# A change to a kernel

A Trainium2 kernel in raw Bass. Each change is traced through the code before it is run; then its result is given, and at the end why.

## The inputs

From the reference program:

~~~python
kernel_name = 'mk_adaln_attn_ffn_d2_seqx_r8_dee0a3'
~~~

The reference program's inputs, by name, type and shape:

~~~text
x: float32 [32, 32, 512]
cond_512: float32 [32, 64]
L0_cond_weights: float32 [4, 32, 32, 3]
L0_cond_biases: float32 [4, 32]
L0_cond_mod_w: float32 [4, 32, 64]
L0_cond_mod_b: float32 [4, 32]
L0_attn_Wqkv: float32 [6144, 512]
L0_attn_Wo: float32 [512, 4096]
L0_cond2_weights: float32 [4, 32, 32, 3]
L0_cond2_biases: float32 [4, 32]
L0_cond2_mod_w: float32 [4, 32, 64]
L0_cond2_mod_b: float32 [4, 32]
L0_ffn_weight: float32 [512, 512]
L0_ffn_lora_A: float32 [8, 512, 16]
L0_ffn_lora_B: float32 [8, 16, 512]
L0_ffn_gw1: float32 [32, 512]
L0_ffn_gb1: float32 [32]
L0_ffn_ln_gamma: float32 [32]
L0_ffn_ln_beta: float32 [32]
L0_ffn_gw2: float32 [8, 32]
L0_ffn_gb2: float32 [8]
L1_cond_weights: float32 [4, 32, 32, 3]
L1_cond_biases: float32 [4, 32]
L1_cond_mod_w: float32 [4, 32, 64]
L1_cond_mod_b: float32 [4, 32]
L1_attn_wq_a: float32 [128, 512]
L1_attn_q_a_ln_w: float32 [128]
L1_attn_wq_b: float32 [4096, 128]
L1_attn_wkv_a: float32 [96, 512]
L1_attn_kv_a_ln_w: float32 [32]
L1_attn_wkv_b: float32 [6144, 32]
L1_attn_wo: float32 [512, 4096]
L1_cond2_weights: float32 [4, 32, 32, 3]
L1_cond2_biases: float32 [4, 32]
L1_cond2_mod_w: float32 [4, 32, 64]
L1_cond2_mod_b: float32 [4, 32]
L1_ffn_W_base: float32 [512, 512]
L1_ffn_b_base: float32 [512]
L1_ffn_W_router: float32 [8, 512]
L1_ffn_A: float32 [8, 16, 512]
L1_ffn_B: float32 [8, 512, 16]
~~~

## The kernel

This version passes the check below. Parts that the changes do not touch are left out, as marked.

~~~python
import math
from contextlib import ExitStack
import numpy as np
import concourse.bass as bass
from concourse import mybir
F32 = mybir.dt.float32
F32R = mybir.dt.float32r
ACT = mybir.ActivationFunctionType
ALU = mybir.AluOpType
AX = mybir.AxisListType
B, C, L = 32, 32, 512
P = 128
R = P // C
# ... lines 14 to 16 left out
TOK = B * C
# ... lines 18 to 25 left out
GQ = NH // NKV
# ... lines 27 to 97 left out
    return np.repeat(np.eye(R, dtype=np.float32), C, 0)
# ... lines 99 to 132 left out
        self.eng, self.sem, self.n = eng, sem, 0
# ... lines 134 to 138 left out
    def link(self, ins):
        self.mark(ins)
        self.wait()
def build(nc, a, out):
    ctx = ExitStack()
    with ctx:
# ... lines 145 to 152 left out
        def sem(name):
            return ctx.enter_context(nc.semaphore(name))
# ... lines 155 to 187 left out
            def take(self, *shape, parts=P):
                n = int(np.prod(shape))
                v = arena[0:parts, self.at:self.at + n]
                self.at += n
                assert self.at <= ARENA, self.at
                if len(shape) == 1:
                    return v
                names = "abcd"[:len(shape)]
                return v.rearrange(f"p ({' '.join(names)}) -> p {' '.join(names)}", **dict(zip(names, shape)))
# ... lines 197 to 199 left out
            def take(self, *shape):
                n = int(np.prod(shape))
                v = spare[:, self.at:self.at + n]
                self.at += n
                assert self.at <= NSPARE, self.at
                names = "abcd"[:len(shape)]
                return v.rearrange(f"p ({' '.join(names)}) -> p {' '.join(names)}", **dict(zip(names, shape)))
# ... lines 207 to 338 left out
        wo1_last = att1.take(GQ, R * P)
        WQL_AT = att1.at
        att1.take(2, GQ, 4 * LAT)
        wcomb = att1.take(8, R, P)
        QA_AT = att1.at
        att1.take(TOK)
        keys_t = att1.take(TOK)
        class Wide(Region):
            def take(self, *shape):
                n = int(np.prod(shape))
                v = wide[:, self.at:self.at + n]
                self.at += n
                assert self.at <= NWIDE, self.at
                if len(shape) == 1:
                    return v
                names = "abcd"[:len(shape)]
                return v.rearrange(f"p ({' '.join(names)}) -> p {' '.join(names)}", **dict(zip(names, shape)))
        beside = Wide()
        a1_ln = beside.take(1, 1 + LAT)
        rope1r = beside.take(2, LAT)
        rope1c = beside.take(C)
        stat1 = beside.take(2, 2, 16)
        rms = beside.take(4, NTILE)
        values1 = beside.take(NTILE, LAT)
        assert beside.at <= 2 * NFWD * C
        q1_odd = beside.take(GQ, TOK)
        flat = beside.take(2, 16, C)
        q_lat = beside.take(GQ, TOK)
        q1 = [att1.take(GQ, TOK), q1_odd]
        qa_hi = rounded("qa_hi", [P, TOK], "arena", QA_AT)
        qa_lo = rounded("qa_lo", [P, TOK], "w_l0", 8 * TOK)
        wql_hi = rounded("wql_hi", [P, 2, GQ, 4 * LAT], "arena", WQL_AT)
        wql_lo = rounded("wql_lo", [P, 2, GQ, 4 * LAT], "xt", 3 * TOK)
        wq_hi = rounded("wq_hi", [P, NH // GQ, GQ * 2 * ROT], "w_l0", sp0.at)
        wq_lo = rounded("wq_lo", [P, NH // GQ, GQ * 2 * ROT], "arena", 0)
        kernel_parts[3][2] = q1_odd.rearrange("p g n -> p (g n)")
        stage1 = acts[:, 0:R * WPART]
        assert R * WPART + GQ * R * P <= NACT
        rows_dram = nc.dram_tensor("kernel_rows", (NET, KERNEL_ROWS, C, SPAN), F32).ap()
        edge_dram = nc.dram_tensor("edge_tokens", (2, 2, R * TOK), F32).ap()
# ... lines 379 to 385 stand in the diff
        w_nope = made[:, 0:2048].rearrange("p (a b) -> p a b", a=16)
        w_kb = made[:, 2048:3072].rearrange("p (a b) -> p a b", a=16)
        w_v = made[:, 3072:4096].rearrange("p (a b) -> p a b", a=NH)
        APPLY = (4, 5, 0)
        EDGE = (6, 7), (2, 3)
        COMPOSE = 6
        TURN = [6, 7]
        HEADS = 4
        HEADS1 = (5, 0)
        OUT1 = (6, 7, 4, 3, 1, 2, 5, 0)
        s_mod = sem("modulation_loaded")
        s_modb = sem("modulation_biases_loaded")
        s_taps = sem("taps_loaded")
        s_factor = sem("tap_factors_loaded")
        s_inscale = sem("input_scales_copied")
        s_setup = sem("setup_loaded")
        s_stream = [sem(f"stream_pair{i}_loaded") for i in range(NGROUP // 2)]
        s_const = sem("constants_made")
        s_style = sem("style_product_done")
        s_sq = sem("squared_scales_ready")
        s_demod = sem("demod_sums_done")
        s_sqrt = sem("demod_roots_ready")
        s_scales = sem("scales_ready")
        s_wblk = [sem(f"net{n}_edge_blocks_ready") for n in range(NET)]
        s_wrep = [sem("net0_replicated_taps_loaded"), sem("replicated_taps_loaded")]
        s_fscale = sem("first_row_scales_ready")
        s_hzero = sem("kernel_zeros_made")
        s_wst0 = [sem(f"l0_first_weights{r}_loaded") for r in range(R)]
        s_wturn = sem("turned_taps_ready")
        s_up = sem("upsampling_taps_ready")
        s_adj = sem("adjoint_blocks_placed")
        s_firsts = sem("first_blocks_ready")
        s_gen0 = sem("net0_first_rows_ready")
        s_gen = sem("first_rows_ready")
        s_cmp = sem("kernel_tile_done")
        s_cev = sem("kernel_tile_scaled")
        s_est = [sem(f"net{n}_kernel_rows_stored") for n in range(NET)]
        s_kern = [sem(f"net{n}_kernel_loaded") for n in range(NET)]
        s_level = sem("level_product_done")
# ... lines 425 to 433 left out
        s_apply = sem("applied_group_done")
# ... lines 435 to 440 left out
        pool_steps = sem("pool_steps")
        s_out = sem("outputs_written")
        s_const_loaded = sem("tables_loaded")
        s_zero = sem("zeros_made")
        s_wst = sem("l0_weights_loaded")
        s_whi = sem("l0_weights_rounded")
        s_wlo = sem("l0_weights_split")
        s_again = sem("stream_loaded_again")
        s_qkv = sem("l0_kq_tile_done")
        s_vt = sem("l0_value_tile_done")
        s_rot = sem("l0_rotary_products_done")
        s_rope = sem("l0_rotary_sum_done")
        s_v = sem("l0_values_copied")
        s_score = sem("l0_scores_done")
        s_pull = sem("scores_turned")
        s_masked = sem("scores_masked")
        s_max = sem("row_maxima_ready")
        s_shift = sem("scores_shifted")
        s_exp = sem("exponentials_ready")
        s_recip = sem("row_sums_inverted")
        s_prob = sem("probabilities_ready")
        s_pt = sem("probabilities_turned")
        s_pv = sem("l0_pv_done")
        s_hhi = sem("l0_heads_rounded")
        s_head = sem("l0_heads_split")
        s_proj = sem("l0_projection_done")
        s_fresh = sem("l0_fresh_added")
        s_fw = [sem(f"ffn{n}_weights_loaded") for n in range(2)]
        s_nat = [sem(f"ffn{n}_token_products_done") for n in range(2)]
        s_natc = [sem(f"ffn{n}_token_products_copied") for n in range(2)]
        s_gact = [sem(f"ffn{n}_gate_scalar_steps") for n in range(2)]
        s_gate = [sem(f"ffn{n}_gate_waiting_for_scalar") for n in range(2)]
        s_both = sem("choices_ready")
        s_count = sem("choices_counted")
        s_lora = [sem(f"ffn{n}_lora_weighted") for n in range(2)]
        s_lturn = [sem(f"ffn{n}_lora_turned") for n in range(2)]
        s_lcopy = [sem(f"ffn{n}_lora_copied") for n in range(2)]
        s_ffn = [sem(f"ffn{n}_output_tile_done") for n in range(2)]
        s_fact = [sem(f"ffn{n}_act_copied") for n in range(2)]
        s_fdve = [sem(f"ffn{n}_dve_copied") for n in range(2)]
        s1_w = sem("l1_arena_weights_loaded")
        s1_wm = sem("l1_factor_weights_loaded")
        s1_wo = [sem(f"l1_wo{p}_loaded") for p in range(3)]
        s1_nat = sem("l1_projection_bank_done")
        s1_natc = sem("l1_projection_copied")
        s1_sq = sem("l1_square_sums_ready")
        s1_root = sem("l1_roots_ready")
        s1_qn = sem("l1_queries_normalised")
        s1_kn = sem("l1_keys_ready")
        s1_turn = sem("l1_turned")
        s1_turnc = sem("l1_turned_copied")
        s1_wq = sem("l1_absorbed_query_done")
        s1_wqc = sem("l1_absorbed_query_copied")
        s1_wc = sem("l1_absorbed_output_done")
        s1_wcc = sem("l1_absorbed_output_copied")
        s1_zero = sem("l1_zeros_made")
        s1_whi = sem("l1_query_weights_rounded")
        s1_wlo = sem("l1_query_weights_split")
        s1_qlo = sem("l1_query_inputs_split")
        s1_wqlo = sem("l1_absorbed_query_split")
        s1_q = sem("l1_query_tile_done")
        s1_shift = sem("l1_scores_shifted_by_dve")
        s1_l = sem("l1_latent_query_tile_done")
        s1_lat = sem("l1_latent_queries_copied")
        s1_rot = sem("l1_rotary_products_done")
        s1_pv = sem("l1_pv_done")
        s1_head = sem("l1_heads_copied")
        s1_flat = sem("l1_probabilities_flat")
        s1_place = sem("l1_probabilities_placed")
        s1_out = sem("l1_output_tile_done")
        s1_oact = sem("l1_act_copied")
        s1_odve = sem("l1_dve_copied")
        s_back = [sem(f"stage{n}_turned_back") for n in range(4)]
        s_added = [sem(f"stage{n}_stream_updated") for n in range(4)]
        SOFT0 = 2 * NKV
        NCMP = 13
        def patched(net):
            return 32 + 16 * net
        block = ctx.enter_context(nc.Block())
        def tokens_of(g):
            return xt[:, :, g * P:(g + 1) * P].rearrange("t r (b c) -> t b r c", b=G)
        def tokens_hi(g):
            return xt_hi[:, :, g * P:(g + 1) * P].rearrange("t r (b c) -> t b r c", b=G)
        def tokens_lo(g):
            return xt_lo[:, g, :, :].rearrange("t r (b c) -> t b r c", b=G)
        def part(i):
            return 2 * i - 1 if i else 0
        def part_o(i):
            return min(2 * i + 2, 2 * NKV - 1)
        def wcols(i):
            return WPART if i % 2 == 0 else 5 * HD
        ring_at, ring_left = {}, []
        def ring_tile(name, left, count):
            ring_at[name] = len(ring_left) % 3
            ring_left.append((left, count))
        for k in range(10):
            ring_tile(("kq", 0, k), s_rot, k + 1)
        for v in range(4):
            ring_tile(("v", 0, v), s_v, v + 1)
        def kq_tiles(i, tiles):
            for k in tiles:
                if i < NKV:
                    ring_tile(("kq", i, k), s_rot, 10 * i + k + 1)
        for i in range(NKV):
            kq_tiles(i + 1, range(8))
            if i == NKV - 2:
                kq_tiles(i + 1, range(8, 10))
            for n in range(4):
                ring_tile(("o", i, n), s_fresh, 8 * i + n + 1)
            if i != NKV - 2:
                kq_tiles(i + 1, range(8, 10))
            for v in range(4 if i % 2 and i + 1 < NKV else 0):
                ring_tile(("v", i + 1, v), s_v, 2 * (i + 1) + v + 1)
            for n in range(4, 8):
# ... lines 555 to 561 stand in the diff
        for k in range(16):
            ring1_tile(("q", k // 8, k % 8), s1_rot, k + 1)
        for i in range(8):
            if i == 3:
                for n in range(8):
                    ring1_tile(("l", 1, n), s1_lat, 8 + n + 1)
            for k in range(8 if i + 2 < 8 else 0):
                ring1_tile(("q", i + 2, k), s1_rot, 8 * (i + 2) + k + 1)
        def latent(i):
            return xt[:, i, :] if i < R else late[:, i - R, :]
        def heads_of(i, half, j, low=False):
            h = heads_buffer(i, half)[low].rearrange("d g (m j q) -> d m g j q", m=4, j=G)
            return h[:, :, :, j, :], ps[:, HEADS + j, :].rearrange("d (m g q) -> d m g q", m=4, g=GQ)
        def conv_blocks(eng, ch, tmp, net, layer, ready):
            n, b = NBLK[layer], BLK0[layer]
            acc = wblk[:, (net + 1) % NET, b:b + n, :]
            t = tmp[:, 0:n * C].rearrange("p (n c) -> p n c", c=C)
            for k in range(TAPS):
                w = wrep[:, net * LAYER + layer, k, :].unsqueeze(1).broadcast_to([P, n, C])
                f = factor[:, k, b:b + n].unsqueeze(2).broadcast_to([P, n, C])
                ch.link(eng.tensor_tensor(acc if k == 0 else t, w, f, ALU.mult))
                if k:
                    last = eng.tensor_tensor(acc, acc, t, ALU.add)
                    if k < TAPS - 1:
                        ch.link(last)
            last.then_inc(ready, 1)
        def first_half_rows(eng, net, h, ready):
            for chunk in range(2):
                dst = first_rows[:, net % 2, chunk, h * HALF:(h + 1) * HALF].rearrange("p (b o) -> p b o", o=C)
                last = eng.tensor_tensor(dst, firsts[:, net, chunk, :].unsqueeze(1).broadcast_to([P, HB, C]),
                                         mid_scale[:, net, 2, h * HB:(h + 1) * HB].unsqueeze(2)
                                         .broadcast_to([P, HB, C]), ALU.mult)
            last.then_inc(ready, 1)
        @block.sync
        def _(sp):
            sp.dma_start(modw[:, :, :], a["modw"]).then_inc(s_mod, 16)
            sp.dma_start(style, a["style"]).then_inc(s_mod, 16)
            sp.dma_start(modb[:, :], a["modb"]).then_inc(s_modb, 16)
            sp.dma_start(factor[:, :, :], a["factor"]).then_inc(s_factor, 16)
# ... lines 601 to 698 left out
                    .then_inc(s_wst, 16)
                if i + 2 < NKV:
                    load_qkv(i + 2)
            sp.wait_ge(s_qkv, 10 * NKV)
            sp.wait_ge(s_vt, 2 * NKV)
            for i in range(2):
                pair = slice(i * HB, (i + 1) * HB)
                sp.dma_start(stream[:, pair, 1:T + 1], a["x"][:, pair, :]).then_inc(s_again, 16)
            sp.wait_ge(s_wblk[NET - 1], LAYER)
            load_kernel(1, 1)
            sp.wait_ge(s_wlo, R * part_o(NKV - 1) + GQ)
            load_levels(1)
            sp.wait_ge(s_hzero, 3)
            load_kernel(1, 0)
            sp.wait_ge(s_hzero, 4)
            load_kernel(1, 2)
            sp.wait_ge(s_proj, 8 * NKV)
            sp.dma_start(f0_in, a["f0_in"]).then_inc(s_fw[0], 16)
            sp.dma_start(f0_main, a["f0_main"]).then_inc(s_fw[0], 16)
            sp.dma_start(f0_out, a["f0_out"]).then_inc(s_fw[0], 16)
            sp.dma_start(f0_rows[:, 0, :], a["f0_rows"]).then_inc(s_fw[0], 16)
            patch(1)
            load_kernel(2, 0)
            load_kernel(2, 1)
            sp.wait_ge(s_hzero, 5)
            load_kernel(2, 2)
            load_levels(2)
            sp.dma_start(a1_in, a["a1_in"]).then_inc(s1_w, 16)
            sp.dma_start(wq1[:, :, 0:ROT], a["a1_pe"]).then_inc(s1_w, 16)
            sp.dma_start(wq1[:, :, ROT:ROT + ROT // 2], a["a1_pe"][:, :, ROT // 2:ROT]).then_inc(s1_w, 16)
            sp.dma_start(wq1[:, :, ROT + ROT // 2:2 * ROT], a["a1_pe"][:, :, 0:ROT // 2]).then_inc(s1_w, 16)
            sp.dma_start(a1_ln[:, 0, :], a["a1_ln"]).then_inc(s1_w, 16)
            sp.dma_start(rope1r, a["rope1r"]).then_inc(s1_w, 16)
            sp.dma_start(rope1c, a["rope1c"]).then_inc(s1_w, 16)
            sp.wait_ge(s_back[1], NGROUP)
            sp.dma_start(w_nope, a["a1_nope"]).then_inc(s1_wm, 16)
            sp.dma_start(w_kb, a["a1_kb"]).then_inc(s1_wm, 16)
            sp.dma_start(w_v, a["a1_v"]).then_inc(s1_wm, 16)
            for i in range(2):
# ... lines 738 to 746 stand in the diff
            sp.dma_start(f1_main, a["f1_main"]).then_inc(s_fw[1], 16)
            sp.wait_ge(s1_pv, 16)
            load_kernel(3, 1)
            sp.wait_ge(s_hzero, 6)
            load_kernel(3, 0)
            sp.wait_ge(s_hzero, 7)
            load_kernel(3, 2)
            load_levels(3)
            patch(3)
            pieces = (0, 2, 4, 6, 7, 8)
            for first, end in zip(pieces, pieces[1:]):
                samples = slice(first * G, end * G)
                sp.wait_ge(s_added[3], end)
                sp.dma_start(out[:, samples, :], stream[:, samples, 1:T + 1]).then_inc(s_out, 16)
            sp.wait_ge(s_out, 16 * (len(pieces) - 1))
        N_SETUP = 16 * 2
        @block.tensor
        def _(pe):
            pe.wait_ge(s_mod, 32)
            for nets, cols in ((slice(0, LAYER), slice(0, P)), (slice(LAYER, NET * LAYER), slice(P, NET * P))):
                pe.matmul(ps[:, 6 if cols.start == 0 else 7, cols], style, modw[:, nets, :].rearrange("p n c -> p (n c)"),
                          start=True, stop=True).then_inc(s_style, 1)
            def demod(nets, bank):
                for net in nets:
                    last = pe.matmul(ps[:, bank, net * P:(net + 1) * P], wsum4[:, net, :],
                                     ssq[:, net, :, :].rearrange("p l b -> p (l b)"), start=True, stop=True)
                last.then_inc(s_demod, 1)
            pe.wait_ge(s_sq, 1)
            demod((0,), 4)
            for _ in range(5):
                pe.matmul(ps[:, COMPOSE - 1, 0:P], ones[:, :], ones[:, :], start=True, stop=True)
            def blk(net, layer, first, count=4):
                b = BLK0[layer] + first
                return wblk[:, (net + 1) % NET, b:b + count, :].rearrange("p n c -> p (n c)")
            def adjoint(net, first, count=4):
                return adj[:, net, first:first + count, :].rearrange("p n c -> p (n c)")
            tile_n = [0]
            def kernel_bank():
                k = tile_n[0]
# ... lines 786 to 839 left out
            def apply(net, g, samples=range(G)):
# ... lines 841 to 849 left out
                if samples[-1] == G - 1:
                    last.then_inc(s_apply, 1)
# ... lines 852 to 1137 left out
                    main(5)
                    pe.wait_ge(s_lcopy[n], 2)
                    for k in range(6):
                        lora(k)
                    for k in range(6, 8):
                        main(k)
                        turn_first(net, ((s_fact[n], 2), (s_fdve[n], 2)), (2 * k - 12, 2 * k - 11))
                        lora(k)
                    return
                for k in range(3):
                    main(k)
                turn_weighted()
                main(3)
                pe.wait_ge(s_lcopy[n], 2)
                for k in range(4):
                    lora(k)
                for k in (4, 5):
                    main(k)
                    turn_first(net, ((s_fact[n], 2), (s_fdve[n], 2)), (2 * k - 8, 2 * k - 7))
                    lora(k)
                lora(6, True)
                main(6, True)
                for q in range(2):
                    last_quarter(q)
            def attention1():
                def project(m):
                    if m == 0:
                        pe.wait_ge(s1_w, 112)
                    if m % 4 == 0:
                        pe.wait_ge(s_patch[m // 4], patched(2))
                    o = ps[:, m // 2, (m % 2) * 256:(m % 2) * 256 + QA + QK1]
                    for r in range(R):
                        last = pe.matmul(o, xt[:, r, m * P:(m + 1) * P], a1_in[:, r, :],
                                         start=(r == 0), stop=(r == R - 1))
                    if m % 2:
                        last.then_inc(s1_nat, 1)
                def absorb_keys(m):
                    ins = pe.matmul(ps[:, 4 + m // 8, (m % 8) * 64:(m % 8 + 1) * 64], w_nope[:, m, :], w_kb[:, m, :],
                                    start=True, stop=True)
                    if m % 8 == 7:
                        ins.then_inc(s1_wq, 1)
                def absorb_output(i):
                    pe.wait_ge(s1_wo[i % 3], 16 * (i // 3 + 1))
                    if i >= 2:
# ... lines 1182 to 1193 stand in the diff
                    absorb_output(i)
                pe.wait_ge(s1_natc, 4)
                pe.wait_ge(s1_qn, 1)
                for m in range(NTILE):
                    last = pe.transpose(ps[:, m // 4, (m % 4) * P:(m % 4 + 1) * P], nat1[:, m, 0:QA], ident[:, :])
                    if m % 4 == 3:
                        last.then_inc(s1_turn, 1)
                pe.wait_ge(s1_kn, 1)
                for m in range(NTILE):
                    last = pe.transpose(ps[:, 2 + m // 4, (m % 4) * P:(m % 4 + 1) * P], keys_n[:, m, :], ident[:, :])
                    if m % 4 == 3:
                        last.then_inc(s1_turn, 1)
                pe.wait_ge(s1_wqc, 2)
                pe.wait_ge(s1_wqlo, 2)
                for m in range(NTILE):
                    last = pe.transpose(ps[:, 4 + m // 4, (m % 4) * P:(m % 4 + 1) * P],
                                        lat_n[:, m].rearrange("p k l -> p (k l)"), ident[:, :])
                    if m % 4 == 3:
                        last.then_inc(s1_turn, 1)
                ring_n = [0]
                def ring(name):
                    n = ring_n[0]
                    ring_n[0] = n + 1
                    if n >= 4:
                        left, count = ring1_left[n - 4]
                        pe.wait_ge(left, count)
                    return ring1_at[name]
                def three(bank, high, low, half):
                    x_hi, x_lo = (x[:, half * HALF:(half + 1) * HALF] for x in (qa_hi, qa_lo))
                    pe.matmul(ps[:, bank, :], high, x_hi, start=True, stop=False)
                    pe.matmul(ps[:, bank, :], high, x_lo, start=False, stop=False)
                    return pe.matmul(ps[:, bank, :], low, x_hi, start=False, stop=True)
                def queries(i, tiles):
                    for k in tiles:
                        bank = ring(("q", i, k))
                        g, half = k // 2, k % 2
                        cols = slice(g * 2 * ROT, (g + 1) * 2 * ROT)
                        if k == 0:
                            pe.wait_ge(s1_wlo, i + 1)
                        three(bank, wq_hi[:, i, cols], wq_lo[:, i, cols], half).then_inc(s1_q, 1)
                def latent_queries(four):
# ... lines 1235 to 1243 stand in the diff
                        if i:
                            pe.wait_ge(s_pull, SOFT0 + 2 * (i - 1) + t + 1)
                        for m in range(4):
                            for j in range(G):
                                b = (4 * t + m) * G + j
                                pe.matmul(ps[32 * j:32 * j + 32, 3 + t, m * P:(m + 1) * P],
                                          keys_t[:, b * C:(b + 1) * C], q1[i % 2][:, :, b * C:(b + 1) * C],
                                          start=(m == 0), stop=True, skip_group_check=True)
                        for m in range(4):
                            for j in range(G):
                                b = (4 * t + m) * G + j
                                last = pe.matmul(ps[32 * j:32 * j + 32, 3 + t, m * P:(m + 1) * P],
                                                 keys_l[rows, b * C:(b + 1) * C], q_lat[rows, :, b * C:(b + 1) * C],
                                                 **ADD)
                        last.then_inc(s_score, 1)
                def pv(i):
                    for half in range(2):
                        pe.wait_ge(s1_place, 2 * i + half + 1)
                        if i:
                            pe.wait_ge(s1_head, 2 * i + half - 1)
                        for m in range(4):
                            q = 4 * half + m
                            for g in range(GQ):
                                last = pe.matmul(ps[32 * g:32 * g + 32, HEADS1[half], m * P:(m + 1) * P],
# ... lines 1268 to 1275 stand in the diff
                    for i in groups:
                        last = pe.matmul(ps[:, OUT1[n], :], wcomb[:, i, r_out, :],
                                         latent(i)[:, half * HALF:(half + 1) * HALF], start=(i == 0), stop=(i == 7))
                    return last
                latent_queries(0)
                queries(0, range(8))
                queries(1, range(8))
                scores(0)
                for i in range(8):
                    if i == 3:
                        latent_queries(1)
                    if i + 2 < 8:
                        queries(i + 2, range(5))
                    if i == 6:
                        pe.wait_ge(s1_rot, 64)
                        pe.wait_ge(s1_lat, 16)
                        pe.wait_ge(s1_head, 10)
                    if i >= 6:
                        out_tile(i - 6, range(5))
                    if i:
                        pv(i - 1)
                    if i + 2 < 8:
                        queries(i + 2, range(5, 8))
                    if i + 1 < 8:
                        scores(i + 1)
                pe.wait_ge(s_pull, SOFT0 + 16)
                pe.wait_ge(s1_head, 14)
                for n in range(6):
                    if n == 3:
                        pv(7)
                    out_tile(n, range(0 if n >= 2 else 5, 7))
                pe.wait_ge(s1_head, 16)
                for n in range(7):
                    out_tile(n, range(7, 8) if n < 6 else range(8)).then_inc(s1_out, 1)
                turn_first(2, ((s1_oact, 2), (s1_odve, 2)), (0, 1))
                out_tile(7, range(4))
                turn_first(2, (), (2, 3))
                out_tile(7, range(4, 8)).then_inc(s1_out, 1)
            attention0()
# ... lines 1315 to 1324 left out
        def _(act):
# ... lines 1326 to 1456 left out
                    act.activation(nat[:, 2 * q:2 * q + 2, 0:width],
                                   ps[:, q, :].rearrange("p (a b) -> p a b", a=2)[:, :, 0:width],
                                   ACT.Copy).then_inc(s_natc[n], 1)
                act.wait_ge(s_gate[n], 1)
                if n == 0:
                    act.activation(col[:, 1, :], col[:, 1, :], ACT.Sqrt, bias=rms_eps[:, 1:2],
                                   scale=1.0 / NGATE).then_inc(s_gact[n], 1)
                    act.wait_ge(s_gate[n], 2)
                    act.activation(col[:, 4, :], col[:, 4, :], ACT.Exp).then_inc(s_gact[n], 1)
                else:
                    act.activation(vote[:, 0], vote[:, 0], ACT.Exp).then_inc(s_gact[n], 1)
                for q in range(2):
                    act.wait_ge(s_lturn[n], q + 1)
                    act.activation(lora_t[:, q * HALF:(q + 1) * HALF], ps[:, 2 + q, :], ACT.Copy)\
                        .then_inc(s_lcopy[n], 1)
                for k in range(0, 8, 2):
                    half, r_out = k // 4, k % 4
                    act.wait_ge(s_ffn[n], k + 1)
                    act.activation(fresh[:, half * 16:half * 16 + 16, r_out, :],
                                   ps[:, FFN_BANK[k], :].rearrange("p (b c) -> p b c", c=C),
                                   ACT.Identity, bias=f1_bias[:, 0, r_out:r_out + 1] if n else 0.0)\
                        .then_inc(s_fact[n], 1)
                if n:
                    act.wait_ge(s_ffn[n], 9)
                    act.activation(fresh[:, 24:32, R - 1, :],
                                   ps[:, FFN_BANK[4], 0:HALF // 2].rearrange("p (b c) -> p b c", c=C),
                                   ACT.Identity, bias=f1_bias[:, 0, R - 1:R]).then_inc(s_fact[n], 1)
            def attention1():
                def copy_projection(q):
                    act.wait_ge(s1_nat, q + 1)
                    act.activation(nat1[:, 2 * q:2 * q + 2, :],
                                   ps[:, q, :].rearrange("p (a b) -> p a b", a=2)[:, :, 0:QA + QK1],
                                   ACT.Copy).then_inc(s1_natc, 1)
                def copy_query_weights(q):
                    act.wait_ge(s1_wq, q + 1)
                    act.activation(wql_hi[:, q].rearrange("p g (i l) -> p g i l", i=4),
                                   ps[:, 4 + q, :].rearrange("p (i g l) -> p g i l", i=4, g=GQ), ACT.Copy).then_inc(s1_wqc, 1)
                def copy_output_weights(i):
                    act.wait_ge(s1_wc, i + 1)
# ... lines 1496 to 1507 stand in the diff
                        act.activation(rms[:, 3, :], rms[:, 1, :], ACT.Sqrt, bias=rms_eps[:, 0:1], scale=1.0 / LAT)\
                            .then_inc(s1_root, 1)
                for q in range(2):
                    act.wait_ge(s1_turn, q + 1)
                    act.activation(qa_hi[:, q * HALF:(q + 1) * HALF], ps[:, q, :], ACT.Copy,
                                   scale=a1_ln[:, 0, 0:1]).then_inc(s1_turnc, 1)
                for q in range(4):
                    act.wait_ge(s1_turn, q + 3)
                    dst = (keys_t, keys_l)[q // 2]
                    act.activation(dst[:, q % 2 * HALF:(q % 2 + 1) * HALF], ps[:, 2 + q, :], ACT.Copy)\
                        .then_inc(s1_turnc, 1)
                def round_queries(i):
                    if i == 0:
                        act.wait_ge(s1_turn, 6)
                    act.activation(wq_hi[:, i, :], wq1[:, GQ * i:GQ * (i + 1), :].rearrange("p h n -> p (h n)"), ACT.Copy)\
                        .then_inc(s1_whi, 1)
                def latents_in(four):
                    if four:
                        act.wait_ge(s_score, SOFT0 + 8)
                    for n in range(8):
                        act.wait_ge(s1_l, 8 * four + n + 1)
                        act.activation(q_lat[:, n // 2, n % 2 * HALF:(n % 2 + 1) * HALF], ps[:, ring1_at["l", four, n], :],
                                       ACT.Copy).then_inc(s1_lat, 1)
                def exponentials(i):
                    for t in range(2):
                        if t == 0:
                            act.wait_ge(s_shift, SOFT0 + i + 1)
                        else:
                            act.wait_ge(s1_shift, i + 1)
                        x = probs1[:, i % 2, t].rearrange("p a b -> p (a b)")
                        act.activation(x, x, ACT.Exp, scale=R1_SCALE).then_inc(s_exp, 1)
                def spread(i, t):
                    act.wait_ge(s1_flat, 2 * i + t + 1)
                    if i:
                        act.wait_ge(s1_pv, 2 * (i - 1) + t + 1)
                    for j in range(G):
                        q = slice(32 * j, 32 * j + 32)
                        last = act.activation(probs1_t[q, 4 * t:4 * t + 4, :, j, :].rearrange("p a g q -> p (a g) q"),
                                              flat[q, t, :, :], ACT.Copy)
# ... lines 1547 to 1583 left out
        def _(dve):
# ... lines 1585 to 1707 left out
            def scale_group(net, g):
                dve.wait_ge(s_apply, 8 * net + g + 1)
# ... lines 1710 to 1788 left out
            def attention0():
# ... lines 1790 to 1804 left out
                def split_heads(i, half):
                    for j in range(G):
                        dve.wait_ge(s_hhi, 8 * i + 4 * half + j + 1)
                        high, made = heads_of(i, half, j)
                        low, _ = heads_of(i, half, j, True)
                        dve.tensor_tensor(low, made, high.bitcast(F32), ALU.subtract).then_inc(s_head, 1)
# ... lines 1811 to 1978 left out
            def attention1():
# ... lines 1980 to 2004 left out
                for q in range(2):
                    dve.wait_ge(s1_wqc, q + 1)
# ... lines 2007 to 2009 left out
                for q in range(2):
                    dve.wait_ge(s1_turnc, q + 1)
                    cols = slice(q * HALF, (q + 1) * HALF)
                    dve.scalar_tensor_tensor(qa_lo[:, cols], ps[:, q, :], a1_ln[:, 0, 0:1], qa_hi[:, cols].bitcast(F32),
                                             ALU.mult, ALU.subtract).then_inc(s1_qlo, 1)
                def rotate(i, k):
# ... lines 2016 to 2018 left out
                    x = ps[:, ring1_at["q", i, k], :].rearrange("p (b s) -> p b s", s=C)
# ... lines 2020 to 2022 left out
                dve.wait_ge(s1_wc, 8)
# ... lines 2024 to 2068 left out
        def _(pool):
# ... lines 2070 to 2147 left out
                    if net == 0 and g < R:
                        if g == 0:
                            pool.wait_ge(s_est[2], 64)
                        split_qkv(0, (g,))
            def edge_blocks(net, layer):
                conv_blocks(pool, ch, tmpw, net, layer, s_wblk[net])
            kernel_zeros(0, 0)
            pool.wait_ge(s_factor, 16)
            first_taps(slice(0, 1))
            upsampled(0, slice(0, 1))
            pool.memset(adj[:, 1:NET], 0.0).then_inc(s_zero, 1)
            first_taps(slice(1, NET))
            taps = wrep.rearrange("p (n l) k c -> p n l k c", l=LAYER)[0:C, :, 1:4]
            ch.link(pool.tensor_tensor(wsum_f[0:C], taps[:, :, :, 0, :], taps[:, :, :, 1, :], ALU.add))
            pool.tensor_tensor(wsum_f[0:C], wsum_f[0:C], taps[:, :, :, 2, :], ALU.add).then_inc(s_levelc, 1)
            upsampled(1, slice(1, 2))
            first_half(1)
            upsampled(2, slice(2, NET))
            first_half(2)
            for layer in range(2):
                edge_blocks(0, layer)
            first_half(3)
            for layer in range(2, LAYER):
                edge_blocks(0, layer)
            pool.wait_ge(s_scales, 1)
            edge_inputs(0)
            def soft_mask(i, n0, probs):
                for t in range(2):
                    pool.wait_ge(s_pull, n0 + 2 * i + t + 1)
                    pool.tensor_tensor(probs[:, t], probs[:, t], causal[:, :].unsqueeze(1)
                                       .broadcast_to([P, 16, C]), ALU.add).then_inc(s_masked, 1)
            def soft_shift(i, n0, probs, stat, tiles=(0, 1)):
                for t in tiles:
                    pool.wait_ge(s_max, n0 + 2 * i + t + 1)
                    pool.tensor_tensor(probs[:, t], probs[:, t], stat[:, t, 0, :].unsqueeze(2)
                                       .broadcast_to([P, 16, C]), ALU.subtract).then_inc(s_shift, 1)
            def soft_scale(i, n0, probs, stat):
                for t in range(2):
                    pool.wait_ge(s_recip, n0 + 2 * i + t + 1)
# ... lines 2187 to 2202 stand in the diff
                        split_queries(i + 2)
                    soft_mask(i, SOFT0, p)
                    soft_shift(i, SOFT0, p, stat1, (0,))
                    soft_scale(i, SOFT0, p, stat1)
            def attention0():
                def rope_add(i, k):
                    n = 10 * i + k
                    pool.wait_ge(s_rot, n + 1)
                    if i and k == 0:
                        pool.wait_ge(s_score, 2 * i)
                    chunk, half = k % (1 + GQ), k // (1 + GQ)
                    pool.tensor_tensor(qk[:, chunk, half * HALF:(half + 1) * HALF], rot[:, k % 2, 0, :],
                                       rot[:, k % 2, 1, :], ALU.add).then_inc(s_rope, 1)
                def split_o(i, parts):
                    for g in parts:
                        pool.wait_ge(s_whi, R * part_o(i) + g + 1)
                        high, low = out_weights(i, g)
                        pool.tensor_tensor(low.rearrange("d r t -> d (r t)"),
                                           stage1[:, g * R * P:(g + 1) * R * P],
                                           high.rearrange("d r t -> d (r t)").bitcast(F32),
                                           ALU.subtract).then_inc(s_wlo, 1)
                for k in range(10):
                    rope_add(0, k)
                split_qkv(1)
                soft_mask(0, 0, probs)
                for i in range(NKV):
                    for k in range(10):
                        if i + 1 < NKV:
                            rope_add(i + 1, k)
                        if i == 0 and k == 0:
                            soft_shift(0, 0, probs, stat)
                        if i < NKV - 1 and k == (1 if i else 2):
                            soft_scale(i, 0, probs, stat)
                        if i == 0 and k == 3:
                            pool.wait_ge(s_est[3], 64)
                        if k in (3, 4, 5):
                            split_o(i, ((0,), (1,), (2, 3))[k - 3])
                        if i < 6 and k == 7:
                            edge_blocks(1 + i // 2, 2 * (i % 2))
# ... lines 2242 to 2266 left out
def lay_out(inp):
# ... lines 2268 to 2318 left out
    a["a1_wo"] = inp["L1_attn_wo"].reshape(T, R, NH // GQ, GQ, VD).transpose(2, 4, 3, 1, 0)\
# ... lines 2320 to 2340 left out
~~~

## The check

Each version is built for the chip and then run in the instruction-level simulator with its race detector on. The run must end, and the outputs must be finite and agree with the reference within bounds. A version can fail by a data race, a semaphore race, a deadlock, NaN or inf, wrong values, a read of memory that it has not written, or a refusal by the build. The simulator fills memory that was never written with NaN and refuses most reads of bytes that still belong to an earlier tile.

## Change 1, to the kernel above

~~~diff
--- before.py
+++ after.py
@@ -379,7 +379,8 @@
         level_dram = nc.dram_tensor("level_rows", (2, NET * B, C), F32).ap()
         att1b = Region()
         att1b.at = att1.at - GQ * TOK
-        wo1 = [att1b.take(GQ, R * P), att1b.take(GQ, R * P), wo1_last]
+        wo1 = [att1b.take(GQ, R * P), att1b.take(GQ, R * P), wo1_last, q_lat.rearrange("p g n -> p (g n)")[:, 0:GQ * R * P]
+               .rearrange("p (g x) -> p g x", g=GQ)]
         probs1_t = fresh[:, :, :, :].rearrange("p b r c -> p (b r c)").rearrange(
             "p (a g j q) -> p a g j q", a=NTILE, g=GQ, j=G)
         made = fresh[:, :, :, :].rearrange("p b r c -> p (b r c)")
@@ -555,7 +556,7 @@
                 ring_tile(("o", i, n), s_fresh, 8 * i + n + 1)
         ring1_at, ring1_left = {}, []
         def ring1_tile(name, left, count):
-            ring1_at[name] = (1, 2, 6, 7)[len(ring1_left) % 4]
+            ring1_at[name] = (6, 7, 1, 2)[len(ring1_left) % 4]
             ring1_left.append((left, count))
         for n in range(8):
             ring1_tile(("l", 0, n), s1_lat, n + 1)
@@ -738,9 +739,12 @@
                 sp.dma_start(wo1[i], a["a1_wo"][i]).then_inc(s1_wo[i], 16)
             patch(2)
             for i in range(2, 8):
-                if i > 2:
-                    sp.wait_ge(s1_wc, i - 2)
-                sp.dma_start(wo1[i % 3], a["a1_wo"][i]).then_inc(s1_wo[i % 3], 16)
+                if i == 3:
+                    sp.wait_ge(s_apply, 8 * 3)
+                    sp.wait_ge(s1_wo[0], 16)
+                if i > 3:
+                    sp.wait_ge(s1_wc, i - 3)
+                sp.dma_start(wo1[i % 4], a["a1_wo"][i]).then_inc(s1_wo[i % 3], 16)
             sp.dma_start(f1_in, a["f1_in"]).then_inc(s_fw[1], 16)
             sp.dma_start(f1_out, a["f1_out"]).then_inc(s_fw[1], 16)
             sp.dma_start(f1_bias[:, 0, :], a["f1_bias"]).then_inc(s_fw[1], 16)
@@ -1182,12 +1186,13 @@
                         pe.wait_ge(s1_wcc, i - 1)
                     for g in range(GQ):
                         last = pe.matmul(ps[32 * g:32 * g + 32, 6 + i % 2, :], w_v[:, GQ * i + g, :],
-                                         wo1[i % 3][:, g, :], start=True, stop=True)
+                                         wo1[i % 4][:, g, :], start=True, stop=True)
                     last.then_inc(s1_wc, 1)
                 conv(2, ((s_fact[0], 4), (s_fdve[0], 4)))
                 pe.wait_ge(s1_wm, 48)
-                for i in range(8):
-                    for m in (range(4), range(4, 6), range(6, 8), ())[min(i, 3)]:
+                absorb_output(0)
+                for i in range(1, 8):
+                    for m in (range(4), range(4, 6), range(6, 8), ())[min(i - 1, 3)]:
                         project(m)
                     for m in (range(4 * (i - 4), 4 * (i - 3)) if i >= 4 else ()):
                         absorb_keys(m)
@@ -1235,9 +1240,13 @@
                     for n in range(8):
                         bank = ring(("l", four, n))
                         g, half = n // 2, n % 2
+                        if not four and n < 4:
+                            pe.wait_ge(s1_qlo, min(n + 1, 2))
+                            pe.wait_ge(s1_turnc, (1, 2, 2, 3)[n])
                         three(bank, wql_hi[:, four, g, :], wql_lo[:, four, g, :], half).then_inc(s1_l, 1)
                 def scores(i):
                     rows = slice(32 * (i % 4), 32 * (i % 4) + 32)
+                    pe.wait_ge(s1_turnc, 6)
                     pe.wait_ge(s1_rot, 8 * (i + 1))
                     pe.wait_ge(s1_lat, 8 * (i // 4 + 1))
                     for t in range(2):
@@ -1268,8 +1277,6 @@
                                                  values1[:, q, :], probs1_t[:, q, g, :, :].rearrange("k j q -> k (j q)"),
                                                  start=True, stop=True)
                         last.then_inc(s1_pv, 1)
-                pe.wait_ge(s1_turnc, 6)
-                pe.wait_ge(s1_qlo, 2)
                 pe.wait_ge(s1_wcc, 8)
                 def out_tile(n, groups):
                     half, r_out = n // 4, n % 4
@@ -1496,12 +1503,12 @@
                     act.activation(wcomb[:, i].rearrange("p r t -> p (r t)"), ps[:, 6 + i % 2, :], ACT.Copy)\
                         .then_inc(s1_wcc, 1)
                 for i in range(8):
-                    for q in ((0, 1), (2,), (3,), ())[min(i, 3)]:
+                    for q in ((), (0, 1), (2,), (3,), ())[min(i, 4)]:
                         copy_projection(q)
                     if i >= 4 and i % 2:
                         copy_query_weights(i // 2 - 2)
                     copy_output_weights(i)
-                    if i == 5:
+                    if i == 4:
                         act.wait_ge(s1_sq, 1)
                         act.activation(rms[:, 2, :], rms[:, 0, :], ACT.Sqrt, bias=rms_eps[:, 0:1], scale=1.0 / QA)\
                             .then_inc(s1_root, 1)
@@ -2187,16 +2194,16 @@
                     pool.tensor_tensor(probs[:, t], probs[:, t], stat[:, t, 1, :].unsqueeze(2)
                                        .broadcast_to([P, 16, C]), ALU.mult).then_inc(s_prob, 1)
             def attention1():
-                pool.wait_ge(s1_wcc, 8)
-                pool.wait_ge(s1_wqc, 2)
-                pool.memset(made, 0.0).then_inc(s1_zero, 1)
-                pool.wait_ge(s1_zero, 1)
                 def split_queries(i):
                     pool.wait_ge(s1_whi, i + 1)
                     pool.tensor_tensor(wq_lo[:, i, :], wq1[:, GQ * i:GQ * (i + 1), :].rearrange("p h n -> p (h n)"),
                                        wq_hi[:, i, :].bitcast(F32), ALU.subtract).then_inc(s1_wlo, 1)
                 split_queries(0)
                 split_queries(1)
+                pool.wait_ge(s1_wcc, 8)
+                pool.wait_ge(s1_wqc, 2)
+                pool.memset(made, 0.0).then_inc(s1_zero, 1)
+                pool.wait_ge(s1_zero, 1)
                 for i in range(8):
                     p = probs1[:, i % 2]
                     if i + 2 < 8:
~~~

### Trace

1. Hunks in order.
- `wo1` gains a fourth buffer, a view of `q_lat`.
- `ring1_tile` banks go from (1,2,6,7) to (6,7,1,2).
- SP: loads 3..7 go to `wo1[i % 4]` but still count on `s1_wo[i % 3]`. Load 3 waits `s_apply` 24 and `s1_wo[0]` 16. Loads 4..7 wait `s1_wc` i-3.
- PE: `absorb_output` reads `wo1[i % 4]`. `absorb_output(0)` moves ahead of the projections, which shift by one trip.
- PE: the `s1_turnc`/`s1_qlo` waits move into `latent_queries` and `scores`.
- ACT: projection copies shift by one trip, and both roots move from trip 5 to trip 4.
- Pool: `split_queries(0)` and `(1)` go ahead of the memset of `made`.

2. Shape of the fourth buffer. `q_lat` is `beside.take(GQ, TOK)`, with TOK = 32*32 = 1024. R = 4 and P = 128, so one weight buffer is GQ*512 elements per partition, half of the GQ*1024 of `q_lat`. The slice and the rearrange fit.

3. Who else touches `q_lat`? Its new writers are load 3 and load 7. Its old writer is `latents_in`, after `s1_l`. PE issues the first `s1_l` matmul only after `pe.wait_ge(s1_wcc, 8)`, and `s1_wcc` 8 needs all eight absorbed products. So both reads, i = 3 and i = 7, are finished before ACT writes latents. Earlier contents of `wide` lie partly in left-out lines; the printed guard is `s_apply` 24, all groups of nets 0, 1 and 2.

4. Buffer reuse. Load 4 overwrites `wo1[0]` after `s1_wc` 1 (product 0 done). Load 5 overwrites `wo1[1]` after 2, load 6 `wo1[2]` after 3, load 7 `wo1[3]` after 4. Each old reader is complete, so there is no write-after-read fault on the weights.

5. Semaphores by trip. PE waits `pe.wait_ge(s1_wo[i % 3], 16 * (i // 3 + 1))`.
- `s1_wo[0]`: loads 0, 3, 6; waits 16, 32, 48.
- `s1_wo[1]`: loads 1, 4, 7; waits 16, 32, 48.
- `s1_wo[2]`: loads 2, 5; waits 16, 32.

Can a later load's increments fill an earlier wait? For load 3, no: SP itself waits `s1_wo[0]` 16 first, so load 0 has landed.

6. Load 4 increments `s1_wo[1]`, as load 1 does. In the old code it followed `s1_wc` 2, and product 1 comes after PE's wait for `s1_wo[1]` 16, so load 1 had landed. Now load 4 follows only `s1_wc` 1, which product 0's last matmul increments. Product 0 waited `s1_wo[0]` 16 and `s1_wm` 48, never `s1_wo[1]`. PE's wait on `s1_wo[1]` 16 sits in `absorb_output(1)`, after that increment and after `project(0..3)`. So in the printed lines neither the landing of load 1 nor PE's wait is ordered before load 4's issue.

7. Does the SP queue close this, since load 1 was issued earlier? The Trainium skill's DMA page says completion is not FIFO per issuing engine: up to 16 engines finish independently, and two DMAs in flight on one semaphore can satisfy the first one's wait by a mixture. SP's wait for load 0 on `s1_wo[0]` says nothing of load 1. `patch(2)` has its body left out, but it comes before the loop. The printed waits between load 1 and load 4 include none on `s1_wo[1]`.

8. The other trips have the same form. Load 5 on `s1_wo[2]` follows `s1_wc` 2, while load 2 is proved landed only by product 2, count 3. Load 6 on `s1_wo[0]` follows count 3, while load 3 is proved by product 3, count 4. Load 7 on `s1_wo[1]` follows count 4, while load 4 is proved by product 4, count 5. Four buffers with three semaphores leave two loads outstanding on one semaphore every time. The ordering gap is fixed in the program, whatever the timing.

9. Ring banks. The transposes occupy banks 0,1 (queries), 2,3 (keys) and 4,5 (latents). Latent tile 0 in bank 6 reads query half 0 and waits `s1_qlo` 1 and `s1_turnc` 1. Tile 1 in bank 7 reads half 1 and waits 2 and 2. Tile 2 in bank 1 waits 2 and 2: both readers of bank 1 are done. Tile 3 in bank 2 waits `s1_turnc` 3, ACT's copy of bank 2. From tile 4 on, `ring` waits `s1_lat`. Banks 6 and 7 are free by `s1_wcc` 8.

10. Removed waits. `scores` now waits `s1_turnc` 6 before writing banks 3 and 4 and reading `keys_t`. `pv` uses banks 5 and 0 only after scores, and bank 0's DVE reader is covered by `s1_qlo` 2. These are closed.

11. Handshake order. PE runs product 0, `project(0..3)`, product 1, `project(4,5)`, product 2, `project(6,7)`, product 3. ACT copies output 0, then projections 0 and 1, output 1, projection 2, output 2, projection 3, output 3. These match. The trip-4 wait on `s1_sq` follows all four projection copies, so no cycle appears. Whether bank 6 is free when product 0 runs ahead of the `s_patch` wait depends on `conv`, whose lines are left out.

12. Pool. `split_queries(0)` waits `s1_whi` 1. ACT issues that rounding after `s1_turn` 6 and, on its in-order queue, after its own eight output copies. PE has read the projections and absorbed weights by then. The memset of `made` still waits `s1_wcc` 8 and `s1_wqc` 2.

13. Ranking. The fault met first is on `s1_wo[1]`, as far as the printed lines show: there PE's wait for 16 can be met by increments of load 1 and load 4 together. The possible consequence, reading `wo1[1]` before it lands, follows from that and needs odd timing; the semaphore fault stands on every schedule. The forecast is a semaphore race report. What could spare it is a detector that treats one queue's DMAs as ordered, though the added wait on `s1_wo[0]` points the other way.

Verdict before the run: it fails with a semaphore race (chance of passing: 13 in 100).

### Result

The version failed with a semaphore race.

~~~text
SemaphoreRace: SP (I-273) increments semaphore 217:l1_wo2_loaded from 16 to 32 and is not ordered after PE (I-4107)'s wait for it >= 16, which can be met by SP (I-266) (incremented it to 16) and also by this update: on hardware the wait may pass after either.
~~~

## Trying a fix

Step 8 found it: I-273 is load 5, I-266 is load 2, and I-4107 is product 2's wait for 16 on semaphore 217. Every load from 3 on must follow its predecessor's landing on the shared semaphore. The change supplies that only for load 3.

~~~diff
--- before.py
+++ after.py
@@ -742,5 +742,6 @@
                 if i == 3:
                     sp.wait_ge(s_apply, 8 * 3)
-                    sp.wait_ge(s1_wo[0], 16)
+                if i >= 3:
+                    sp.wait_ge(s1_wo[i % 3], 16 * (i // 3))
                 if i > 3:
                     sp.wait_ge(s1_wc, i - 3)
~~~

Before loads 3 to 7 SP now waits for 16, 16, 16, 32, 32, so each increment follows those PE's earlier wait counted. No semaphore is added, which matters with 217 already among 256. Every wait needs only loads already issued, so no cycle arises. The early query split, the moved waits and the `q_lat` buffer's later uses did not run to the end; each looks ordered, but left-out lines keep some doubt. Chance of passing: 83 in 100.

The patched version passed the check.

The run confirms the cure, though not on a chip. Ordering each load after the shared semaphore's previous landing suffices, but the cause's "must follow its predecessor's landing" is too strong: following PE's wait for that landing would also do. The try's "217 already among 256" is also wrong: 217 is the number that the message gives to `s1_wo[2]`, not a count, and the printed code creates 37 more semaphores after it. With the patch, loads i and i-3 never overlap, so at most three of these loads are in flight. The fourth buffer stays. No run tested the other hunks alone.

## Why change 1 failed

An increment that a `>=` wait does not count is safe when it is ordered after that wait, or after the increments which the wait counted. Before the change, `sp.wait_ge(s1_wc, i - 2)` put load 5 after product 2, and so after PE's wait. The Trainium skill's DMA page gives the ground: engines finish separately. On a chip, product 2 could read `wo1[2]` partly stale if load 2 were that late (not run).

The trace in hindsight. The forecast was right. Steps 6 to 8 decided it, and step 8 names the reported pair: "Load 5 on `s1_wo[2]` follows `s1_wc` 2". Step 13 says "The fault met first is on `s1_wo[1]`"; the reported one is on `s1_wo[2]`. In the printed lines nothing orders the `s1_wo[1]` pair, but the left-out body of `patch(2)` stands between loads 1 and 4, and the message does not show why that pair was not named. Step 8's "every time" is too wide: load 3 waits for `s1_wo[0]` 16. For loads 2 and 5 the result settles the doubt over a detector that orders one queue's DMAs. The patched version keeps the fourth buffer, the bank order, the moved waits and the early query split, which supports steps 3, 9, 10 and 12. Steps 3, 7 and 11 touched left-out lines.

To carry over. When a DMA ring gains a buffer or its reuse wait is loosened, check the semaphore index and the expected counts against the new ring size. For each load, find what orders it after the consumer's wait for the previous load on the same semaphore, or after that load's landing.
